# First-image table build: a third input buffer with deeper prefetch, parameter loads and bias folding moved into a scheduled job, and part of the normalising, row-copy and weight work moved to GpSimd

A Trainium2 kernel in Tile, reviewed for correctness before it was run.

## The reference

~~~python
import numpy as np
import jax
import jax.numpy as jnp
def _softmax(x, axis=-1):
    return jax.nn.softmax(x, axis=axis)
def _gelu(x):
    return jax.nn.gelu(x, approximate=True)
def _silu(x):
    return jax.nn.silu(x)
def _sigmoid(x):
    return jax.nn.sigmoid(x)
def _layernorm(x, axis=-1, eps=1e-5):
    m = jnp.mean(x, axis=axis, keepdims=True)
    v = jnp.var(x, axis=axis, keepdims=True)
    return (x - m) / jnp.sqrt(v + eps)
def _scatter_add(tgt, idx, src, axis=0):
    return tgt.at[idx].add(src)
def _segment_sum(src, seg, n):
    return jax.ops.segment_sum(src, seg, n)
kernel_name = 'mk_metaformer_d2_conv_nchw128_67af74'
def setup_inputs(seed: int = 0):
    np.random.seed(seed)
    _w = jnp.asarray
    def _rec_inputs():
        import jax
        import jax.numpy as jnp
        _gk = jax.random.key(seed)
        x = 7.22e-05 + 1 * jax.random.normal(jax.random.fold_in(_gk, 1), (4, 128, 128, 128), jnp.float32)
        return x
    x = _rec_inputs()
    def _L0_conv_setup():
        import jax, jax.numpy as jnp
        import numpy as np
        from jax import lax
        K = 3
        PAD = 1
        def _offset_conv(x, w_off):
            return lax.conv_general_dilated(x, w_off, window_strides=(1, 1), padding=((PAD, PAD), (PAD, PAD)), dimension_numbers=('NCHW', 'OIHW', 'NCHW'))
        def _bilinear_gather(x, py, px):
            B, C, H, W = x.shape
            y0 = jnp.floor(py)
            x0 = jnp.floor(px)
            y1 = y0 + 1.0
            x1 = x0 + 1.0
            wy1 = py - y0
            wy0 = 1.0 - wy1
            wx1 = px - x0
            wx0 = 1.0 - wx1
            def corner(iy, ix, w):
                valid = (iy >= 0) & (iy <= H - 1) & (ix >= 0) & (ix <= W - 1)
                iyc = jnp.clip(iy, 0, H - 1).astype(jnp.int32)
                ixc = jnp.clip(ix, 0, W - 1).astype(jnp.int32)
                g = jax.vmap(lambda img, yy, xx: img[:, yy, xx])(x, iyc, ixc)
                return g * (w * valid.astype(x.dtype))[:, None]
            return corner(y0, x0, wy0 * wx0) + corner(y0, x1, wy0 * wx1) + corner(y1, x0, wy1 * wx0) + corner(y1, x1, wy1 * wx1)
        def _deform_forward(x, w_off, w_conv):
            B, C, H, W = x.shape
            offset = _offset_conv(x, w_off)
            Ho, Wo = (offset.shape[2], offset.shape[3])
            off = offset.reshape(B, K * K, 2, Ho, Wo)
            dy, dx = (off[:, :, 0], off[:, :, 1])
            ky, kx = jnp.meshgrid(jnp.arange(K), jnp.arange(K), indexing='ij')
            base_y = (jnp.arange(Ho) - PAD)[None, :, None] + ky.reshape(-1)[:, None, None]
            base_x = (jnp.arange(Wo) - PAD)[None, None, :] + kx.reshape(-1)[:, None, None]
            py = base_y.astype(x.dtype)[None] + dy
            px = base_x.astype(x.dtype)[None] + dx
            sampled = _bilinear_gather(x, py, px)
            O = w_conv.shape[0]
            return jnp.einsum('bckhw,ock->bohw', sampled, w_conv.reshape(O, C, K * K))
        key = jax.random.key(seed)
        k1, k2, k3 = jax.random.split(key, 3)
        B, C, H, W, O = (4, 128, 128, 128, 128)
        x = jax.random.normal(k1, (B, C, H, W), dtype=jnp.float32)
        w_off = jax.random.normal(k2, (2 * K * K, C, K, K), dtype=jnp.float32) * 0.01
        w_conv = jax.random.normal(k3, (O, C, K, K), dtype=jnp.float32) * 0.05
        return {'x': x, 'w_off': w_off, 'w_conv': w_conv}
    _L0_conv_all = _L0_conv_setup()
    _L0_conv_in = {k: v for k, v in _L0_conv_all.items() if k in ('w_off', 'w_conv', )}
    del _L0_conv_all
    def _L0_ffn_setup():
        import jax, jax.numpy as jnp
        import numpy as np
        B, N, D, C, E, K = (8, 8192, 128, 128, 8, 2)
        key = jax.random.key(seed)
        k0, k1, k2 = jax.random.split(key, 3)
        x = jax.random.normal(k0, (B, N, D), dtype=jnp.float32)
        router_w = jax.random.normal(k1, (D, E), dtype=jnp.float32) * 0.05
        router_b = jnp.zeros((E,), dtype=jnp.float32)
        expert_w = jax.random.normal(k2, (E, D, C), dtype=jnp.float32) * (1.0 / np.sqrt(D))
        expert_b = jnp.zeros((E, C), dtype=jnp.float32)
        return {'x': x, 'router_w': router_w, 'router_b': router_b, 'expert_w': expert_w, 'expert_b': expert_b}
    _L0_ffn_all = _L0_ffn_setup()
    _L0_ffn_in = {k: v for k, v in _L0_ffn_all.items() if k in ('router_w', 'router_b', 'expert_w', 'expert_b', )}
    del _L0_ffn_all
    def _L1_conv_setup():
        import jax, jax.numpy as jnp
        import numpy as np
        B, CIN, COUT, H, W = (8, 128, 128, 128, 128)
        key = jax.random.key(seed)
        kx, ka, kb = jax.random.split(key, 3)
        x = jax.random.normal(kx, (B, CIN, H, W), dtype=jnp.float32)
        alphas = jax.random.normal(ka, (COUT, CIN), dtype=jnp.float32)
        betas = jax.random.normal(kb, (COUT, CIN), dtype=jnp.float32)
        return {'x': x, 'alphas': alphas, 'betas': betas}
    _L1_conv_all = _L1_conv_setup()
    _L1_conv_in = {k: v for k, v in _L1_conv_all.items() if k in ('alphas', 'betas', )}
    del _L1_conv_all
    def _L1_ffn_setup():
        import jax, jax.numpy as jnp
        import numpy as np
        B, S, D, E, H, O, K = (512, 2048, 128, 64, 512, 128, 8)
        key = jax.random.key(seed)
        k0, k1, k2, k3 = jax.random.split(key, 4)
        x = jax.random.normal(k0, (B, S, D), dtype=jnp.float32)
        gate_w = jax.random.normal(k1, (E, D), dtype=jnp.float32) * (1.0 / np.sqrt(D))
        gate_b = jnp.zeros((E,), dtype=jnp.float32)
        weight1 = jax.random.uniform(k2, (E, D + 1, H), dtype=jnp.float32, minval=-1.0, maxval=1.0) * (1.0 / np.sqrt(D + 1))
        weight2 = jax.random.uniform(k3, (E, H + 1, O), dtype=jnp.float32, minval=-1.0, maxval=1.0) * (1.0 / np.sqrt(H + 1))
        return {'x': x, 'gate_w': gate_w, 'gate_b': gate_b, 'weight1': weight1, 'weight2': weight2}
    _L1_ffn_all = _L1_ffn_setup()
    _L1_ffn_in = {k: v for k, v in _L1_ffn_all.items() if k in ('gate_w', 'gate_b', 'weight1', 'weight2', )}
    del _L1_ffn_all
    return {
        "x": x,
        "L0_conv_w_off": _L0_conv_in["w_off"],
        "L0_conv_w_conv": _L0_conv_in["w_conv"],
        "L0_ffn_router_w": _L0_ffn_in["router_w"],
        "L0_ffn_router_b": _L0_ffn_in["router_b"],
        "L0_ffn_expert_w": _L0_ffn_in["expert_w"],
        "L0_ffn_expert_b": _L0_ffn_in["expert_b"],
        "L1_conv_alphas": _L1_conv_in["alphas"],
        "L1_conv_betas": _L1_conv_in["betas"],
        "L1_ffn_gate_w": _L1_ffn_in["gate_w"],
        "L1_ffn_gate_b": _L1_ffn_in["gate_b"],
        "L1_ffn_weight1": _L1_ffn_in["weight1"],
        "L1_ffn_weight2": _L1_ffn_in["weight2"],
    }
def reference(x, L0_conv_w_off, L0_conv_w_conv, L0_ffn_router_w, L0_ffn_router_b, L0_ffn_expert_w, L0_ffn_expert_b, L1_conv_alphas, L1_conv_betas, L1_ffn_gate_w, L1_ffn_gate_b, L1_ffn_weight1, L1_ffn_weight2):
    import jax
    import jax.numpy as jnp
    def _L0_conv_ref(x, w_off, w_conv):
        import jax, jax.numpy as jnp
        import numpy as np
        from jax import lax
        K = 3
        PAD = 1
        def _offset_conv(x, w_off):
            return lax.conv_general_dilated(x, w_off, window_strides=(1, 1), padding=((PAD, PAD), (PAD, PAD)), dimension_numbers=('NCHW', 'OIHW', 'NCHW'))
        def _bilinear_gather(x, py, px):
            B, C, H, W = x.shape
            y0 = jnp.floor(py)
            x0 = jnp.floor(px)
            y1 = y0 + 1.0
            x1 = x0 + 1.0
            wy1 = py - y0
            wy0 = 1.0 - wy1
            wx1 = px - x0
            wx0 = 1.0 - wx1
            def corner(iy, ix, w):
                valid = (iy >= 0) & (iy <= H - 1) & (ix >= 0) & (ix <= W - 1)
                iyc = jnp.clip(iy, 0, H - 1).astype(jnp.int32)
                ixc = jnp.clip(ix, 0, W - 1).astype(jnp.int32)
                g = jax.vmap(lambda img, yy, xx: img[:, yy, xx])(x, iyc, ixc)
                return g * (w * valid.astype(x.dtype))[:, None]
            return corner(y0, x0, wy0 * wx0) + corner(y0, x1, wy0 * wx1) + corner(y1, x0, wy1 * wx0) + corner(y1, x1, wy1 * wx1)
        def _deform_forward(x, w_off, w_conv):
            B, C, H, W = x.shape
            offset = _offset_conv(x, w_off)
            Ho, Wo = (offset.shape[2], offset.shape[3])
            off = offset.reshape(B, K * K, 2, Ho, Wo)
            dy, dx = (off[:, :, 0], off[:, :, 1])
            ky, kx = jnp.meshgrid(jnp.arange(K), jnp.arange(K), indexing='ij')
            base_y = (jnp.arange(Ho) - PAD)[None, :, None] + ky.reshape(-1)[:, None, None]
            base_x = (jnp.arange(Wo) - PAD)[None, None, :] + kx.reshape(-1)[:, None, None]
            py = base_y.astype(x.dtype)[None] + dy
            px = base_x.astype(x.dtype)[None] + dx
            sampled = _bilinear_gather(x, py, px)
            O = w_conv.shape[0]
            return jnp.einsum('bckhw,ock->bohw', sampled, w_conv.reshape(O, C, K * K))
        return _deform_forward(x, w_off, w_conv)
    def _L0_ffn_ref(x, router_w, router_b, expert_w, expert_b):
        import jax, jax.numpy as jnp
        import numpy as np
        B, N, D, C, E, K = (8, 8192, 128, 128, 8, 2)
        router_probs = jax.nn.softmax(x @ router_w + router_b, axis=-1)
        top_p, top_i = jax.lax.top_k(router_probs, K)
        top_p = top_p / jnp.sum(top_p, axis=-1, keepdims=True)
        expert_out = jnp.einsum('bnd,edc->bnec', x, expert_w) + expert_b
        gathered = jnp.take_along_axis(expert_out, top_i[..., None], axis=2)
        return jnp.einsum('bnk,bnkc->bnc', top_p, gathered)
    def _L1_conv_ref(x, alphas, betas):
        import jax, jax.numpy as jnp
        import numpy as np
        B, CIN, COUT, H, W = (8, 128, 128, 128, 128)
        x_fft = jnp.fft.fft2(x, axes=(-2, -1))
        re, im = (x_fft.real, x_fft.imag)
        new_real = jnp.einsum('oi,bihw->bohw', alphas, re) + jnp.einsum('oi,bihw->bohw', betas, im)
        new_imag = jnp.einsum('oi,bihw->bohw', betas, re) - jnp.einsum('oi,bihw->bohw', alphas, im)
        y = jnp.fft.ifft2(new_real + 1j * new_imag, axes=(-2, -1))
        return jnp.real(y).astype(jnp.float32)
    def _L1_ffn_ref(x, gate_w, gate_b, weight1, weight2):
        import jax, jax.numpy as jnp
        import numpy as np
        B, S, D, E, H, O, K = (512, 2048, 128, 64, 512, 128, 8)
        Bn, Sn, Dn = x.shape
        logits = jnp.einsum('bsd,ed->bse', x, gate_w) + gate_b
        probs = jax.nn.softmax(logits, axis=1)
        vals, idx = jax.lax.top_k(probs.transpose(0, 2, 1), K)
        topv = vals.transpose(0, 2, 1)
        topi = idx.transpose(0, 2, 1)
        flat_idx = topi.reshape(Bn, K * E)
        gathered = jnp.take_along_axis(x, flat_idx[:, :, None], axis=1)
        gathered = gathered.reshape(Bn, K, E, Dn)
        pooled = jnp.einsum('bked,bke->bed', gathered, topv)
        ones = jnp.ones((E, Bn, 1), dtype=x.dtype)
        h = jnp.concatenate([pooled.transpose(1, 0, 2), ones], axis=-1)
        h = jax.nn.gelu(jnp.einsum('ebd,edh->ebh', h, weight1), approximate=False)
        h = jnp.concatenate([h, ones], axis=-1)
        out = jnp.einsum('ebh,eho->ebo', h, weight2)
        out = out.transpose(1, 0, 2)
        weighted = jnp.einsum('beo,bke->bkeo', out, topv).reshape(Bn, K * E, O)
        outputs = jnp.zeros((Bn, Sn, O), dtype=x.dtype)
        outputs = outputs.at[jnp.arange(Bn)[:, None], flat_idx].add(weighted)
        return outputs
    def _gn(v, G=32, eps=1e-5):
        B_, C_, H_, W_ = v.shape
        g = v.reshape(B_, G, C_ // G, H_, W_)
        m = jnp.mean(g, axis=(2, 3, 4), keepdims=True)
        s = jnp.var(g, axis=(2, 3, 4), keepdims=True)
        return ((g - m) / jnp.sqrt(s + eps)).reshape(v.shape)
    def _ln_c(v, eps=1e-6):
        m = jnp.mean(v, axis=1, keepdims=True)
        s = jnp.var(v, axis=1, keepdims=True)
        return (v - m) / jnp.sqrt(s + eps)
    def _ln_t(v, eps=1e-5):
        m = jnp.mean(v, axis=-1, keepdims=True)
        s = jnp.var(v, axis=-1, keepdims=True)
        return (v - m) / jnp.sqrt(s + eps)
    def _to_tokens(v):
        B_, C_, H_, W_ = v.shape
        return v.reshape(B_, C_, H_ * W_).transpose(0, 2, 1)
    def _from_tokens(t, like):
        B_, C_, H_, W_ = like.shape
        return t.transpose(0, 2, 1).reshape(B_, C_, H_, W_)
    x = x + _L0_conv_ref(_ln_c(x), L0_conv_w_off, L0_conv_w_conv)
    t = _to_tokens(x)
    t = t + _L0_ffn_ref(_ln_t(t), L0_ffn_router_w, L0_ffn_router_b, L0_ffn_expert_w, L0_ffn_expert_b)
    x = _from_tokens(t, x)
    x = x + _L1_conv_ref(_ln_c(x), L1_conv_alphas, L1_conv_betas)
    t = _to_tokens(x)
    t = t + _L1_ffn_ref(_ln_t(t), L1_ffn_gate_w, L1_ffn_gate_b, L1_ffn_weight1, L1_ffn_weight2)
    x = _from_tokens(t, x)
    return x
_drawn_inputs = setup_inputs
def setup_inputs(seed=0):
    import zlib
    import numpy as np
    out = dict(_drawn_inputs(seed))
    spreads = {'L0_ffn_router_b': (0.0, 0.1), 'L0_ffn_expert_b': (0.0, 0.1), 'L1_ffn_gate_b': (0.0, 0.1)}
    factors = {'L1_conv_betas': 8.0, 'L1_ffn_gate_w': 8.0, 'L1_ffn_weight1': 8.0, 'L1_ffn_weight2': 8.0}
    for name, (base, spread) in spreads.items():
        noise = np.random.default_rng([zlib.crc32(name.encode()), seed]).standard_normal(out[name].shape)
        drawn = base * np.exp(spread * noise) if base else spread * noise
        out[name] = jnp.asarray(drawn.astype(out[name].dtype))
    for name, factor in factors.items():
        out[name] = (out[name] * factor).astype(out[name].dtype)
    return out
~~~

## The kernel before

This version passed the check below.

Parts that the change does not touch are left out, as marked.

~~~python
from contextlib import ExitStack
import concourse.bass as bass
import concourse.tile as tile
from concourse import mybir
from concourse.masks import make_identity
from concourse._compat import with_exitstack
F32 = mybir.dt.float32
I32 = mybir.dt.int32
U32 = mybir.dt.uint32
AF = mybir.ActivationFunctionType
ALU = mybir.AluOpType
AX = mybir.AxisListType
PSUM = bass.MemoryType.PSUM
DRAM = bass.MemoryType.DRAM
P = 128
NB = 4
NTOK = P * P
E0 = 8
E1 = 64
RUNS = 64
HID = 512
NJ = HID // P
TOPK = 8
KEPT = TOPK // 2
EC = 4
NC = E1 // EC
LATE = NB - 1
TAPS = 9
EPS_C = 1e-6
EPS_T = 1e-5
RB = 8
CB = 16
TW = P + 1
TC = P + 2
OWN = 9
LEFT = (
# ... lines 37 to 43 left out
AHEAD = 6
HOP = 3
FIRST = 3
BANKS = 6
AFTER = 11
SPACE = 13
BLOCK = 84
FILL = "fill"
DONE = "done"
# ... lines 53 to 66 left out
class Turns:
# ... lines 68 to 73 left out
    def start(self, job, wait=0, later=False):
        self.jobs.append([job, self.slot + wait, False, later])
    def resume(self, one):
        what = next(one[0], DONE)
# ... lines 78 to 98 left out
def row_groups():
# ... lines 100 to 104 left out
    return groups
def runs_of(runs, first, step):
    if len({n for _, _, n in runs}) > 1:
        return [(slice(s, s + n), first(y, n)) for s, y, n in runs]
# ... lines 109 to 118 left out
def metaformer_kernel(
# ... lines 120 to 122 left out
    w_off: bass.AP,
    w_conv: bass.AP,
    router_w: bass.AP,
    router_b: bass.AP,
    expert_w: bass.AP,
    expert_b: bass.AP,
    alphas: bass.AP,
    gate_w: bass.AP,
    gate_b: bass.AP,
    weight1: bass.AP,
    weight2: bass.AP,
    out: bass.AP,
):
    nc = tc.nc
    out_cm = out.rearrange("b c h w -> b c (h w)")
    const = ctx.enter_context(tc.tile_pool(name="const", bufs=1))
    dram = ctx.enter_context(tc.tile_pool(name="dram", bufs=1, space=DRAM))
    ident = const.tile([P, P], F32, name="ident")
    make_identity(nc, ident)
    eps_c = const.tile([P, 1], F32, name="eps_c")
    nc.vector.memset(eps_c, EPS_C)
    eps_t = const.tile([P, 1], F32, name="eps_t")
    nc.vector.memset(eps_t, EPS_T)
    x2_d = [dram.tile([NTOK, P], F32, name=f"x2_d{b}") for b in range(NB)]
    def x2_cols(b):
        return x2_d[b].rearrange("(x y) c -> x (y c)", y=P)
    best = [const.tile([P, RUNS, TOPK], F32, name=f"best{i}") for i in range(2)]
    best_at = [const.tile([P, RUNS, TOPK], U32, name=f"best_at{i}") for i in range(2)]
    nmax = [const.tile([P, P // 4], F32, name=f"nmax{i}") for i in range(2)]
    esum = [const.tile([P, P // 4], F32, name=f"esum{i}") for i in range(2)]
    iota = const.tile([P, RUNS * TOPK], F32, name="iota")
    token = [const.tile([P, KEPT], F32, name=f"token{b}") for b in range(NB)]
    index = [const.tile([P, KEPT], I32, name=f"index{b}") for b in range(NB)]
    val = [const.tile([P, KEPT], F32, name=f"val{b}") for b in range(NB)]
    with ExitStack() as main:
        wts = main.enter_context(tc.tile_pool(name="wts", bufs=1))
        phase_a, sampling = (main.enter_context(ExitStack()) for _ in range(2))
        pa = phase_a.enter_context(tc.tile_pool(name="pa", bufs=2, side="right"))
        pt = phase_a.enter_context(tc.tile_pool(name="pt", bufs=1, side="right"))
        pb = main.enter_context(tc.tile_pool(name="pb", bufs=2))
        pw = sampling.enter_context(tc.tile_pool(name="pw", bufs=2))
        pg = sampling.enter_context(tc.tile_pool(name="pg", bufs=AHEAD))
        p_x = main.enter_context(tc.tile_pool(name="p_x", bufs=BANKS, space=PSUM))
        p_s = main.enter_context(tc.tile_pool(name="p_s", bufs=1, space=PSUM))
        tabs = main.enter_context(tc.tile_pool(name="tabs", bufs=2, space=DRAM))
        def bank(shape, name):
            return p_x.tile(shape, F32, name=name, tag="bank")
        eng = Engines(tc)
        turns = Turns()
        sums = p_s.tile([P, 4, P], F32, name="sums")
        small = p_s.tile([P, HID], F32, name="small")
        w = 2 * 4 * 4 * TAPS
        spread = small[:, 0:w].rearrange("p (i s k) -> p i s k", i=2, s=4)
        router = small[:, w : w + 2 * 4 * E0].rearrange("p (i s e) -> p i s e", i=2, s=4)
        class Image:
            def __init__(self, b):
                self.b = b
                self.table = tabs.tile([TW * TC, 2 * P], F32, name=f"table{b}", tag="table")
                self.grid = self.table.rearrange("(i j) e -> i j e", j=TC)
                self.index = pw.tile([P, P, TAPS], I32, name=f"index{b}", tag="index")
                self.weight = {}
                self.xc = {}
                self.z = {}
                self.tails = {}
                self.read = self.normed = self.continued = self.sent = 0
                self.offsets = self.placed = self.known = 0
                self.left = 0
                self.direct = P // RB
                self.rooms = {}
            def room(self, q):
                return pw.tile(
                    [P, CB, TAPS, 4],
                    F32,
                    name=f"weight{self.b}_{q}",
                    tag="weight",
                    bufs=3 * P // CB // 2,
                )
            def load(self, t):
                self.xc[t] = pa.tile([P, RB, P], F32, name="xc", tag="xc")
                eng.sync.dma_start(
                    out=self.xc[t], in_=x[self.b, :, t * RB : (t + 1) * RB, :]
                )
            def border(self):
                eng.sync.dma_start(
                    out=self.grid[0:P, 0 : TC : TC - 1, :],
                    in_=zeros.unsqueeze(1).to_broadcast([P, 2, 2 * P]),
                )
                eng.sync.dma_start(
                    out=self.grid[P:TW, 0 : TC : TC - 1, :],
                    in_=zeros[0:1].unsqueeze(1).to_broadcast([1, 2, 2 * P]),
                )
        first = Image(0)
        first.direct = AFTER
        for i in range(P // CB // 2):
            for q in (P // CB // 2 - 1 - i, P // CB // 2 + i):
                first.rooms[q] = first.room(q)
        first.load(0)
        first.load(1)
        woff_sb = wts.tile([P, 3, P // 2], F32, name="woff_sb")
        nc.vector.memset(woff_sb, 0.0)
        nc.sync.dma_start(out=woff_sb[:, :, 0 : 6 * TAPS], in_=w_off)
        wconv_sb = wts.tile([P, TAPS, P], F32, name="wconv_sb")
        nc.sync.dma_start(out=wconv_sb, in_=w_conv)
        rw_sb = wts.tile([P, E0], F32, name="rw_sb")
        nc.sync.dma_start(out=rw_sb, in_=router_w)
        rb_bc = wts.tile([P, E0], F32, name="rb_bc")
        nc.sync.dma_start(out=rb_bc, in_=router_b.unsqueeze(0).to_broadcast([P, E0]))
        ew_sb = wts.tile([P, E0, P], F32, name="ew_sb")
        nc.sync.dma_start(out=ew_sb, in_=expert_w.rearrange("e d c -> d e c"))
        zeros = wts.tile([P, 2 * P], F32, name="zeros")
        nc.vector.memset(zeros, 0.0)
        pads = [wts.tile([P, 4, P + 2], F32, name=f"pad{i}") for i in range(4)]
        for pad in pads:
            nc.vector.memset(pad, 0.0)
        flat_pads = [pad.rearrange("p y x -> p (y x)")[:, 0:HID].unsqueeze(1) for pad in pads]
        aT_sb = wts.tile([P, P], F32, name="aT_sb")
        nc.sync.dma_start(out=aT_sb, in_=alphas)
        gwT_sb = wts.tile([P, 2 * E1], F32, name="gwT_sb")
        gb_sb = wts.tile([P, 1], F32, name="gb_sb")
        for h in range(2):
            nc.sync.dma_start(out=gwT_sb[:, h * E1 : (h + 1) * E1], in_=gate_w)
            nc.sync.dma_start(out=gb_sb[h * E1 : (h + 1) * E1], in_=gate_b.unsqueeze(1))
        blank = wts.tile([P, P], F32, name="blank")
        nc.vector.memset(blank, 0.0)
        flip = wts.tile([P, P], F32, name="flip")
        nc.gpsimd.memset(flip, 0.0)
        for base in (0, -P):
            nc.gpsimd.affine_select(
                out=flip,
                in_=flip,
# ... lines 253 to 258 left out
        iota_i = pb.tile([P, RUNS * TOPK], I32, name="iota_i", tag="junk", bufs=1)
        nc.gpsimd.iota(iota_i, pattern=[[1, RUNS * TOPK]], base=0, channel_multiplier=0)
        nc.vector.tensor_copy(iota, iota_i)
        by_i = wts.tile([P, CB, 3, 3], I32, name="by_i")
        nc.gpsimd.iota(by_i, pattern=[[1, CB], [1, 3], [0, 3]], base=0, channel_multiplier=0)
        by = wts.tile([P, CB, TAPS], F32, name="by")
        nc.vector.tensor_copy(by, by_i.rearrange("p y a b -> p y (a b)"))
        bx_i = wts.tile([P, 3, 3], I32, name="bx_i")
        nc.gpsimd.iota(bx_i, pattern=[[0, 3], [1, 3]], base=0, channel_multiplier=1)
        bx = wts.tile([P, TAPS], F32, name="bx")
        nc.vector.tensor_copy(bx, bx_i.rearrange("p a b -> p (a b)"))
        e_i = wts.tile([P, E0], I32, name="e_i")
        nc.gpsimd.iota(e_i, pattern=[[1, E0]], base=0, channel_multiplier=0)
        e_f = wts.tile([P, E0], F32, name="e_f")
        nc.vector.tensor_copy(e_f, e_i)
        def stats_tile(pool, n, tag):
            return pool.tile([P, n, 2], F32, name=f"{tag}_mv", tag=f"{tag}_mv")
        def stats(pool, rows, mv, tag):
            n = len(rows)
            st = pool.tile([P, n, 6], F32, name=f"{tag}_st", tag=f"{tag}_st", bufs=1 if n > 2 else 2)
# ... lines 279 to 284 left out
        def scales(pool, mv, n, eps, tag):
            r = pool.tile([P, n], F32, name=f"{tag}_rs", tag=f"{tag}_rs")
# ... lines 287 to 290 left out
            nb = pool.tile([P, n], F32, name=f"{tag}_nb", tag=f"{tag}_nb")
            eng.vector.scalar_tensor_tensor(nb, mv[:, :, 0], -1.0, r, ALU.mult, ALU.mult)
            return r, nb
        def normalise(src, dst, n, rn):
            r, nb = rn
            for i in range(n):
                eng.scalar.activation(
                    dst(i), src(i), AF.Identity, bias=nb[:, i : i + 1], scale=r[:, i : i + 1]
                )
        def transposes(src, n, by=None):
            tr = bank([P, n, P], "tr")
            for i in range(n):
                if by is None:
                    eng.tensor.transpose(tr[:, i, :], src(i), ident)
                else:
                    eng.tensor.matmul(
                        tr[:, i, :], lhsT=src(i), rhs=by, is_transpose=True, start=True, stop=True
                    )
            return tr
        centre = pb.tile([P, P], F32, name="centre", tag="junk", bufs=1)
        eng.vector.tensor_scalar(centre, ident, -1.0 / P, None, ALU.add)
        def with_bias(w, bias):
            pw_c = bank(list(w.shape), "centred")
            eng.tensor.matmul(pw_c, lhsT=centre, rhs=w, start=True, stop=True)
            eng.vector.scalar_tensor_tensor(w, bias, 1.0 / P, pw_c, ALU.mult, ALU.add)
        with_bias(rw_sb, rb_bc)
        for h in range(2):
            eb_bc = pb.tile([P, 4, P], F32, name="eb_bc", tag="lq")
            eng.sync.dma_start(
                out=eb_bc,
                in_=expert_b[4 * h : 4 * h + 4].unsqueeze(0).to_broadcast([P, 4, P]),
            )
            with_bias(ew_sb[:, 4 * h : 4 * h + 4, :], eb_bc)
        def padding(t, h, row, read, padded):
            yield FILL
            tr = transposes(row, 4)
            read.append(h)
            yield turns.hop
            eng.scalar.copy(pads[(2 * t + h) % 4][:, :, 1 : P + 1], tr)
            padded.append(h)
        def offsets(im, t, padded):
            while len(padded) < 2:
                yield 1
            yield 1
            yield FILL
            po = bank([P, 4, P], "po")
            for k in range(3):
# ... lines 338 to 346 left out
            os = pa.tile([P, 4, P], F32, name="os", tag="os", bufs=1)
            eng.scalar.copy(os, po)
            yield 1
            q, i0 = divmod(RB * t, CB)
            while im.offsets < t or im.placed < q - 1:
                yield 1
            im.offsets = t + 1
            yield FILL
            tr = bank([P, 4, 2, P // 2], "tr")
            for i in range(4):
# ... lines 357 to 360 left out
            if i0 == 0:
                im.z[q] = pa.tile([P, CB + 2, 6 * TAPS], F32, name=f"z{im.b}_{q}", tag="z")
                if q == 0:
                    eng.vector.memset(im.z[q][:, 0, :], 0.0)
                else:
                    eng.scalar.copy(im.z[q - 1][:, CB + 1, :], tr[:, 0, 0, 0 : 6 * TAPS])
            eng.scalar.copy(
                im.z[q][:, 1 + i0 : 1 + i0 + RB, :].rearrange("p (h i) o -> p h i o", h=2),
                tr[:, :, :, 0 : 6 * TAPS].rearrange("p i h o -> p h i o"),
            )
            if i0 == 0 and q > 0:
                eng.scalar.copy(im.z[q][:, 0, :], im.z[q - 1][:, CB, :])
                turns.start(positions(im, q - 1), 1)
            if RB * t + RB == P:
                eng.vector.memset(im.z[q][:, CB + 1, :], 0.0)
                turns.start(positions(im, q), 1)
        def again(im, t):
            xc = pa.tile([P, RB, P], F32, name="xc", tag="xc")
            eng.sync.dma_start(
                out=xc,
                in_=im.grid[t * RB : (t + 1) * RB, 1 : P + 1, P : 2 * P].rearrange("i x c -> x i c"),
            )
            yield 2
            padded = []
            for h in range(2):
                turns.start(padding(t, h, lambda i, h=h: xc[:, 4 * h + i, :], [], padded))
            yield from offsets(im, t, padded)
        def block(im, t):
            while im.continued < t - 1 or im.sent < t - 1 or im.read < 2 * t:
                yield 1
            last = t == P // RB
            ent = pa.tile([P, RB + 1, P], F32, name=f"ent{im.b}_{t}", tag="ent")
            if t == 0:
                eng.vector.memset(ent[:, 0, :], 0.0)
            if last:
                eng.vector.memset(ent[:, 1, :], 0.0)
            else:
                if t == 0 and 0 not in im.xc:
                    im.load(0)
                xc = im.xc.pop(t)
                if (t + 1) * RB < P and t + 1 not in im.xc:
                    im.load(t + 1)
            im.tails[t] = ent[:, RB, :]
            halves, padded = [], []
            def half(h):
                yield FILL
                tr = transposes(lambda i: xc[:, 4 * h + i, :], 4)
                im.read += 1
                yield turns.hop
                raw = pa.tile([P, 4, P], F32, name="raw", tag="raw")
                eng.scalar.copy(raw, tr)
                yield 1
                mv = stats_tile(pa, 4, "a")
                for i in range(0, 4, 2):
                    yield from stats(pa, [raw[:, i + j, :] for j in range(2)], mv[:, i : i + 2], "a")
                    if i == 0 and turns.hop > 1:
                        yield 1
                yield 1
                rn = yield from scales(pa, mv, 4, eps_c, "a")
                yield 1
                if turns.hop == 1:
                    r, nb = rn
                    for i in range(1, 4, 2):
                        eng.vector.tensor_scalar(
                            ent[:, 1 + 4 * h + i, :],
                            raw[:, i, :],
                            r[:, i : i + 1],
                            nb[:, i : i + 1],
                            ALU.mult,
                            ALU.add,
                        )
                    even = r[:, 0:4:2], nb[:, 0:4:2]
                    normalise(
                        lambda i: raw[:, 2 * i, :], lambda i: ent[:, 1 + 4 * h + 2 * i, :], 2, even
                    )
                else:
                    normalise(
                        lambda i: raw[:, i, :], lambda i: ent[:, 1 + 4 * h + i, :], 4, rn
                    )
                yield 1
                if t < im.direct:
                    yield from padding(t, h, lambda i: ent[:, 1 + 4 * h + i, :], halves, padded)
                else:
                    halves.append(h)
            if not last:
                yield 1
                turns.start(half(0))
                yield turns.hop
                turns.start(half(1))
                if t < im.direct:
                    turns.start(offsets(im, t, padded))
            while im.normed < t:
                yield 1
            if t > 0:
                eng.scalar.copy(ent[:, 0, :], im.tails.pop(t - 1))
                im.continued = t
            while not last and len(halves) < 2:
                yield 1
            im.normed = t + 1
            n = 1 if last else RB
            i0 = t * RB
            yield 1
            pairs = ent[:, 0:2, :].rearrange("p i c -> p (i c)").unsqueeze(1)
            pairs = bass.AP(
                pairs.tensor, pairs.offset, [pairs.ap[0], [P, n], [1, 2 * P]]
            )
            eng.sync.dma_start(
                out=im.grid[i0 : i0 + n, 1 : P + 1, :].rearrange("i x e -> x i e"), in_=pairs
            )
            im.sent = t + 1
            im.left -= 1
        def axis_of(pos, which):
            lo = pt.tile([P, CB, TAPS], F32, name=f"lo{which}", tag=f"lo{which}")
            li = pt.tile([P, CB, TAPS], I32, name=f"li{which}", tag="li")
            up = pt.tile([P, CB, TAPS], F32, name=f"up{which}", tag="up")
            w = pt.tile([P, 2, CB, TAPS], F32, name=f"w{which}", tag=f"w{which}")
            eng.vector.tensor_scalar(pos, pos, 0.0, float(TW), ALU.max, ALU.min)
            yield 0
            eng.vector.tensor_copy(li, pos)
# ... lines 480 to 485 left out
            yield 0
            eng.vector.tensor_scalar(lo, lo, float(TW - 1), None, ALU.min)
            yield 1
            eng.vector.tensor_tensor(w[:, 1], pos, lo, ALU.subtract)
# ... lines 490 to 493 left out
        def positions(im, q):
            while im.known < q:
                yield 1
            rows = slice(q * CB, (q + 1) * CB)
            z = im.z.pop(q).rearrange("p y (a o) -> p y a o", a=3)
            off = pt.tile([P, CB, 2 * TAPS], F32, name="off", tag="off")
            eng.vector.tensor_tensor(off, z[:, 0:CB, 0, :], z[:, 1 : CB + 1, 1, :], ALU.add)
# ... lines 501 to 505 left out
            py = pt.tile([P, CB, TAPS], F32, name="py", tag="py")
# ... lines 507 to 509 left out
            px = pt.tile([P, CB, TAPS], F32, name="px", tag="px")
            eng.vector.tensor_tensor(
                px, off[:, :, :, 1], bx.unsqueeze(1).to_broadcast([P, CB, TAPS]), ALU.add
            )
            yield 1
            ylo, wy = yield from axis_of(py, "y")
            xlo, wx = yield from axis_of(px, "x")
            eng.vector.scalar_tensor_tensor(xlo, ylo, float(TC), xlo, ALU.mult, ALU.add)
            yield 0
            eng.vector.tensor_copy(im.index[:, rows, :], xlo)
            im.weight[q] = im.rooms.pop(q, None) or im.room(q)
            for s in range(4):
                if s % 2 == 0:
                    yield 1
                eng.vector.tensor_tensor(
                    im.weight[q][:, :, :, s], wy[:, s % 2], wx[:, s // 2], ALU.mult
                )
            im.known = q + 1
            im.left -= 1
        def table_of(im, pitch):
            base = turns.slot
            im.left = P // RB + 1 + P // CB
            for t in range(P // RB + 1):
                while turns.slot < base + int(t * pitch):
                    yield 1
                turns.start(block(im, t))
        def later_offsets(im):
            for t in range(im.direct, P // RB):
                turns.start(again(im, t))
                yield SPACE
        class Group:
# ... lines 541 to 544 left out
            def begin(self):
                self.xg = pb.tile([P, 4, P], F32, name="xg", tag="xg")
                for s, rows in runs_of(
                    self.runs,
                    lambda y, n: x[self.b, :, y : y + n, :].rearrange("c y x -> c (y x)"),
                    P,
                ):
                    eng.sync.dma_start(
                        out=self.xg[:, s, :].rearrange("p s x -> p (s x)"), in_=rows
                    )
            def weights(self, parity):
                self.w = spread[:, parity]
                for s, y, n in self.runs:
                    while n:
                        c = min(n, CB - y % CB)
                        w = self.im.weight[y // CB][:, y % CB : y % CB + c]
                        eng.scalar.copy(
                            self.w[:, s : s + c], w.rearrange("p y k s -> p y (k s)")
                        )
                        s, y, n = s + c, y + c, n - c
            def convolved(self, k):
# ... lines 566 to 568 left out
                if k + 1 == FIRST:
# ... lines 570 to 576 left out
                    for s in range(4):
                        eng.tensor.matmul(
                            sums[:, s, :], lhsT=self.xg[:, s, :], rhs=ident, start=False, stop=False
                        )
                for i in range(0 if k + 1 == FIRST else k, k + 1):
                    for s in range(4):
                        eng.tensor.matmul(
                            sums[:, s, :],
                            lhsT=self.sT[i][:, s, :],
                            rhs=wconv_sb[:, i, :],
                            start=False,
                            stop=(i + 1 == TAPS and s == 3),
                        )
                if k + 1 == TAPS:
                    yield turns.hop
                    yield from mixed(self)
        class Chunk:
            def __init__(self, group, k):
                self.group, self.k = group, k
                self.shared = k > 0
            def gather(self):
                self.g = pg.tile([P, 4, 4, P], F32, name="g", tag="g")
                im = self.group.im
                for s, y in enumerate(self.group.rows):
                    eng.gpsimd.indirect_dma_start(
                        out=self.g[:, s].rearrange("p v c -> p (v c)"),
                        out_offset=None,
# ... lines 604 to 608 left out
            def weighted(self):
                n = 3 if self.shared else 4
                g = self.g[:, 0:n]
                w = self.group.w[:, 0:n, 4 * self.k : 4 * self.k + 4]
# ... lines 613 to 634 left out
            def moved(self):
                group = self.group
                group.sT[self.k] = pb.tile([P, 4, P], F32, name="sT", tag="sT", bufs=5)
# ... lines 638 to 640 left out
        def mixed(group):
            b, minus, runs = group.b, group.minus, group.runs
            x1 = pb.tile([P, 4, P], F32, name="x1", tag="x1", bufs=4)
# ... lines 644 to 655 left out
            n1 = pb.tile([P, 4, P], F32, name="n1", tag="norm", bufs=2)
# ... lines 657 to 661 left out
            nT = pb.tile([P, 4, P], F32, name="nT", tag="nT", bufs=3)
# ... lines 663 to 668 left out
            m8 = pb.tile([P, 4, E0], F32, name="m8", tag="m8", bufs=1)
            i8 = pb.tile([P, 4, E0], U32, name="i8", tag="i8", bufs=1)
# ... lines 671 to 673 left out
            share = pb.tile([P, 4, 2], F32, name="share", tag="share")
            e2 = pb.tile([P, 4], F32, name="e2", tag="e2")
# ... lines 676 to 683 left out
            ix = pb.tile([P, 4, 2], F32, name="ix", tag="ix")
# ... lines 685 to 692 left out
            oh = pb.tile([P, 4, 2, E0], F32, name="oh", tag="oh", bufs=1)
# ... lines 694 to 707 left out
            gate = pb.tile([P, 4, E0], F32, name="gate", tag="gate")
# ... lines 709 to 729 left out
            for n in range(8):
# ... lines 731 to 738 left out
                if s % 2 and turns.hop == 1:
                    part = own.tile([P, 4, P], F32, name="part", tag="part", bufs=2)
# ... lines 741 to 775 left out
            xn1 = pb.tile([P, 4, P], F32, name="xn1", tag="norm", bufs=2)
# ... lines 777 to 781 left out
            xfT = pb.tile([P, 4, P], F32, name="xfT", tag="xfT", bufs=1)
# ... lines 783 to 791 left out
            x2 = pb.tile([P, 4, P], F32, name="x2", tag="x2", bufs=2)
# ... lines 793 to 802 left out
            tn2 = pb.tile([P, 4, P], F32, name="tn2", tag="norm", bufs=2)
# ... lines 804 to 808 left out
            tn2T = pb.tile([P, 4, P], F32, name="tn2T", tag="tn2T", bufs=1)
# ... lines 810 to 818 left out
            lq = pb.tile([P, 4, P], F32, name="lq", tag="lq")
# ... lines 820 to 845 left out
        def chosen(b):
            p = b % 2
            small = lambda name, n=KEPT, dtype=F32: pb.tile([P, n], dtype, name=name, tag=name, bufs=1)
# ... lines 849 to 867 left out
            for k in range(KEPT):
                junk = pb.tile([P, RUNS * TOPK], F32, name="junk", tag="junk", bufs=1)
# ... lines 870 to 907 left out
        class Weights:
            def __init__(self, room):
                self.room, self.tiles, self.loaded, self.begun = room, {}, 0, {}
            def there(self, i):
                return i in self.tiles and turns.slot >= self.begun[i] + 6
            def load(self, upto):
                while self.loaded < min(upto, 2 * NC):
                    self.begun[self.loaded] = turns.slot
# ... lines 916 to 933 left out
        class Experts:
            def __init__(self, bs, weights, depth, pace):
                self.bs, self.weights, self.depth, self.pace = bs, weights, depth, pace
                m = self.m = len(bs)
                self.given = late.tile([P, E1 * m + 32], F32, name="given", tag="given", bufs=1)
                eng.vector.memset(self.given, 0.0)
                self.units = late.tile([P, NJ, E1 * m + 32], F32, name="units", tag="units", bufs=1)
                eng.vector.memset(self.units[:, :, E1 * m :], 0.0)
                self.outT = late.tile([P, m, 2, E1], F32, name="outT", tag="outT", bufs=1)
# ... lines 943 to 953 left out
            def taken(self, b):
# ... lines 955 to 957 left out
                tok = self.tok[b] = late.tile([P, KEPT, P], F32, name=f"tok{b}", tag=f"tok{b % LATE}", bufs=1)
# ... lines 959 to 972 left out
                tn = late.tile([P, KEPT, P], F32, name="tn", tag="two", bufs=3)
# ... lines 974 to 978 left out
                sum4 = late.tile([P, P], F32, name="sum4", tag="one")
# ... lines 980 to 993 left out
                share = self.share[b] = late.tile(
                    [P, KEPT, P], F32, name=f"share{b}", tag=f"share{b % LATE}", bufs=1
                )
                for k in range(KEPT):
                    wide = late.tile([P, P], F32, name="wide", tag="one")
# ... lines 999 to 1004 left out
                    same = late.tile([P, P, KEPT], F32, name="same", tag="two", bufs=3)
# ... lines 1006 to 1015 left out
            def network(self):
# ... lines 1017 to 1019 left out
                def first_layer(c):
# ... lines 1021 to 1036 left out
                    hidden = late.tile([P, HID], F32, name="hidden", tag="two", bufs=3)
# ... lines 1038 to 1057 left out
                def second_layer(c):
# ... lines 1059 to 1076 left out
                    outs = late.tile([P, 2, P], F32, name="outs", tag="two", bufs=3)
# ... lines 1078 to 1116 left out
            def give(self, b):
# ... lines 1118 to 1124 left out
                outs = late.tile([P, P], F32, name="outs", tag="one")
# ... lines 1126 to 1148 left out
            def sent(self, tiles):
                def load(b, t):
                    xt = self.part()
                    eng.sync.dma_start(
# ... lines 1153 to 1194 left out
        class Ending(Experts):
            def network(self):
# ... lines 1197 to 1200 left out
                alone = [late.tile([P, NC // 2, EC, 32], F32, name="w", tag="w", bufs=4) for _ in range(2)]
# ... lines 1202 to 1219 left out
                for c in range(NC):
                    w1 = weights.tiles.pop(c)
                    for e in range(EC):
                        eng.tensor.matmul(
# ... lines 1224 to 1228 left out
                        )
                    weights.load(c + 1 + self.depth)
                    yield 1
                hidden = late.tile([P, HID], F32, name="hidden", tag="two", bufs=3)
                eng.scalar.copy(hidden, sums.rearrange("p s c -> p (s c)"))
                yield FILL
                tr = bank([P, NJ, EC, 32], "trh")
                for j in range(NJ):
# ... lines 1237 to 1241 left out
                yield turns.hop
                some = self.units[:, :, 0:E1]
                eng.vector.tensor_tensor(
                    some.rearrange("p j (c e) -> p j c e", e=EC),
# ... lines 1246 to 1251 left out
                def outputs(c):
                    po = bank([P, 4, P], "po2")
                    for i in range(4):
                        while NC + c + i not in weights.tiles:
                            yield 1
                        w2 = weights.tiles.pop(NC + c + i)
                        for j in range(NJ):
                            for e in range(EC):
# ... lines 1260 to 1266 left out
                                )
                        weights.load(NC + c + i + 1 + self.depth)
                    yield 1
                    outs = late.tile([P, 4, P], F32, name="outs", tag="two", bufs=3)
                    eng.scalar.copy(outs, po)
                    yield 1
                    yield FILL
                    pt2 = bank([P, 4, EC, 32], "pt2")
                    for i in range(4):
# ... lines 1276 to 1280 left out
                    for h in range(2):
# ... lines 1282 to 1286 left out
                        )
                    done.append(c)
                for c in range(0, NC, 4):
                    turns.start(outputs(c), later=True)
# ... lines 1291 to 1294 left out
                while len(done) < 5:
                    yield 1
                tiles = [(b, t) for t in range(P // RB)]
                for i in range(self.streams):
                    turns.start(self.sent(tiles[i :: self.streams]), later=True)
        groups = row_groups()
        orders = [groups[::-1]] + [groups] * (NB - 1)
        slots = len(groups) * TAPS
        total = NB * slots
        images = {0: first}
        first.border()
        turns.start(table_of(first, pitch=5))
        while turns.jobs:
            turns.steps()
            turns.fills(0)
            turns.slot += 1
        def ahead():
            for i in range(OWN + 2):
                ending.weights.load(i + 1)
                yield 3
        def biases():
            for whole, bias, to, n in (
                (HID, weight1[:, P, :], b1T, NJ),
                (P, weight2[:, HID, :], b2T.unsqueeze(1), 1),
            ):
                rows = late.tile([E1, whole], F32, name="rows", tag="two", bufs=3)
                eng.sync.dma_start(out=rows, in_=bias)
                yield 3
                yield FILL
                pbt = bank([P, n, E1], "pbt")
                for j in range(n):
                    eng.tensor.transpose(
                        pbt[:, j, :],
                        rows.rearrange("e (p j) -> e j p", j=n)[:, j, :],
                        ident[:E1, :E1],
                    )
                yield turns.hop
                eng.vector.tensor_copy(to, pbt)
        def in_turn():
            for b in range(NB):
                for number, (rows_of, minus, runs) in enumerate(orders[b]):
                    im = images[b]
                    if im.sent <= P // RB or not im.weight.keys() >= {y // CB for y in rows_of}:
                        raise ValueError("a table is late")
                    group = Group(images[b], number, rows_of, minus, runs)
# ... lines 1340 to 1350 left out
        while n < total + 3 or turns.jobs:
            turns.slot = start + 2 * n
            b, k = divmod(n, slots)
            if n == 0:
                turns.start(later_offsets(first))
            lag = 0 if b else SPACE * (P // RB - AFTER + 2)
            if k == (lag + 1) // 2 and b + 1 < NB:
                images[b + 1] = Image(b + 1)
                images[b + 1].border()
                pitch = (2 * (slots - AHEAD) - BLOCK - lag) / (P // RB)
                turns.start(table_of(images[b + 1], pitch))
            if n + 1 < total:
                chunk[n + 1].weighted()
            turns.steps()
            if n + 1 < total and chunk[n + 1].shared:
                chunk[n + 1].weighted_too()
            if 0 <= n < total:
# ... lines 1368 to 1373 left out
            turns.steps()
            if n >= 0 and n + 3 < total and (n + 3) % TAPS == 0:
                chunk[n + 3].group.weights((n + 3) // TAPS % 2)
            turns.fills(0)
            if n == LATE * slots:
                phase_a.close()
                late = main.enter_context(tc.tile_pool(name="late", bufs=2, side="right"))
                b1T = late.tile([P, NJ, E1], F32, name="b1T", tag="b1T", bufs=1)
                b2T = late.tile([P, E1], F32, name="b2T", tag="b2T", bufs=1)
                turns.start(biases(), later=True)
                part = lambda: late.tile([P, 2, HID], F32, name="w", tag="w", bufs=4)
                rooms = [[part(), part()], [part(), part()], flat_pads]
                rooms.append([pw.tile([P, 2, HID], F32, name="w", tag="index")])
                for _ in range(2):
                    rooms[-1].append(
                        pw.tile([P, 1, HID], F32, name="w", tag="weight", bufs=3 * P // CB // 2)
                    )
                middle = Experts(range(LATE), Weights(lambda i: rooms[i % 4]), 4, 3)
                middle.part = part
                middle.streams = 2
# ... lines 1394 to 1400 left out
            if n == total + 1:
                turns.hop = 1
                sampling.close()
                own = main.enter_context(tc.tile_pool(name="own", bufs=OWN))
# ... lines 1405 to 1410 left out
                def room(i):
                    i %= OWN + 3 + len(LEFT)
                    if i < OWN:
                        return own.tile([P, EC, HID], F32, name="w", tag="w")
                    i -= OWN
                    if i == 1:
                        return [
                            pool.tile([P, 1, HID], F32, name="w", tag=tag, bufs=1)
# ... lines 1419 to 1422 left out
                    return [
                        pb.tile([P, one[1], HID], F32, name="w", tag=one[0], bufs=one[2])
# ... lines 1425 to 1429 left out
                ending.part = lambda: own.tile([P, 2, HID], F32, name="w", tag="w")
# ... lines 1431 to 1434 left out
def kernel(**inputs):
# ... lines 1436 to 1456 left out
    for name, a in given.items():
        a = np.ascontiguousarray(a)
        arrays[f"in_{name}"] = a
        args.append(
            nc.dram_tensor(
# ... lines 1462 to 1464 left out
    args.append(nc.dram_tensor("out_0", (NB, P, P, P), F32, kind="ExternalOutput").ap())
# ... lines 1466 to 1470 left out
~~~

## The change

The opening phase, which builds the first image's gather table before any sampling can start, should get shorter. Image rows are prefetched two blocks ahead through a third `xc` buffer. Weights that are not needed yet are loaded by a `parameters()` job started 40 slots in, so the first image rows and `w_off` are at the front of the DMA traffic. While `turns.hop == 1`, GpSimd takes three of every four normalised rows, the carried row copy and the bilinear weight products, which frees VectorE and ScalarE.

~~~diff
--- before.py
+++ after.py
@@ -197,9 +197,9 @@
                     tag="weight",
                     bufs=3 * P // CB // 2,
                 )
             def load(self, t):
-                self.xc[t] = pa.tile([P, RB, P], F32, name="xc", tag="xc")
+                self.xc[t] = pa.tile([P, RB, P], F32, name="xc", tag="xc", bufs=3)
                 eng.sync.dma_start(
                     out=self.xc[t], in_=x[self.b, :, t * RB : (t + 1) * RB, :]
                 )
             def border(self):
@@ -215,34 +215,26 @@
         first.direct = AFTER
         for i in range(P // CB // 2):
             for q in (P // CB // 2 - 1 - i, P // CB // 2 + i):
                 first.rooms[q] = first.room(q)
-        first.load(0)
-        first.load(1)
+        for t in range(3):
+            first.load(t)
         woff_sb = wts.tile([P, 3, P // 2], F32, name="woff_sb")
         nc.vector.memset(woff_sb, 0.0)
         nc.sync.dma_start(out=woff_sb[:, :, 0 : 6 * TAPS], in_=w_off)
         wconv_sb = wts.tile([P, TAPS, P], F32, name="wconv_sb")
-        nc.sync.dma_start(out=wconv_sb, in_=w_conv)
         rw_sb = wts.tile([P, E0], F32, name="rw_sb")
-        nc.sync.dma_start(out=rw_sb, in_=router_w)
         rb_bc = wts.tile([P, E0], F32, name="rb_bc")
-        nc.sync.dma_start(out=rb_bc, in_=router_b.unsqueeze(0).to_broadcast([P, E0]))
         ew_sb = wts.tile([P, E0, P], F32, name="ew_sb")
-        nc.sync.dma_start(out=ew_sb, in_=expert_w.rearrange("e d c -> d e c"))
         zeros = wts.tile([P, 2 * P], F32, name="zeros")
         nc.vector.memset(zeros, 0.0)
         pads = [wts.tile([P, 4, P + 2], F32, name=f"pad{i}") for i in range(4)]
         for pad in pads:
             nc.vector.memset(pad, 0.0)
         flat_pads = [pad.rearrange("p y x -> p (y x)")[:, 0:HID].unsqueeze(1) for pad in pads]
         aT_sb = wts.tile([P, P], F32, name="aT_sb")
-        nc.sync.dma_start(out=aT_sb, in_=alphas)
         gwT_sb = wts.tile([P, 2 * E1], F32, name="gwT_sb")
         gb_sb = wts.tile([P, 1], F32, name="gb_sb")
-        for h in range(2):
-            nc.sync.dma_start(out=gwT_sb[:, h * E1 : (h + 1) * E1], in_=gate_w)
-            nc.sync.dma_start(out=gb_sb[h * E1 : (h + 1) * E1], in_=gate_b.unsqueeze(1))
         blank = wts.tile([P, P], F32, name="blank")
         nc.vector.memset(blank, 0.0)
         flip = wts.tile([P, P], F32, name="flip")
         nc.gpsimd.memset(flip, 0.0)
@@ -309,19 +301,35 @@
             return tr
         centre = pb.tile([P, P], F32, name="centre", tag="junk", bufs=1)
         eng.vector.tensor_scalar(centre, ident, -1.0 / P, None, ALU.add)
         def with_bias(w, bias):
+            yield FILL
             pw_c = bank(list(w.shape), "centred")
             eng.tensor.matmul(pw_c, lhsT=centre, rhs=w, start=True, stop=True)
+            yield turns.hop
             eng.vector.scalar_tensor_tensor(w, bias, 1.0 / P, pw_c, ALU.mult, ALU.add)
-        with_bias(rw_sb, rb_bc)
-        for h in range(2):
-            eb_bc = pb.tile([P, 4, P], F32, name="eb_bc", tag="lq")
-            eng.sync.dma_start(
-                out=eb_bc,
-                in_=expert_b[4 * h : 4 * h + 4].unsqueeze(0).to_broadcast([P, 4, P]),
-            )
-            with_bias(ew_sb[:, 4 * h : 4 * h + 4, :], eb_bc)
+            yield 1
+        def parameters():
+            eng.sync.dma_start(out=ew_sb, in_=expert_w.rearrange("e d c -> d e c"))
+            eng.sync.dma_start(out=rw_sb, in_=router_w)
+            eng.sync.dma_start(out=rb_bc, in_=router_b.unsqueeze(0).to_broadcast([P, E0]))
+            biases = []
+            for h in range(2):
+                biases.append(pb.tile([P, 4, P], F32, name="eb_bc", tag="lq"))
+                eng.sync.dma_start(
+                    out=biases[h],
+                    in_=expert_b[4 * h : 4 * h + 4].unsqueeze(0).to_broadcast([P, 4, P]),
+                )
+            yield 5
+            eng.sync.dma_start(out=wconv_sb, in_=w_conv)
+            eng.sync.dma_start(out=aT_sb, in_=alphas)
+            for h in range(2):
+                eng.sync.dma_start(out=gwT_sb[:, h * E1 : (h + 1) * E1], in_=gate_w)
+                eng.sync.dma_start(out=gb_sb[h * E1 : (h + 1) * E1], in_=gate_b.unsqueeze(1))
+            yield 5
+            yield from with_bias(rw_sb, rb_bc)
+            for h in range(2):
+                yield from with_bias(ew_sb[:, 4 * h : 4 * h + 4, :], biases[h])
         def padding(t, h, row, read, padded):
             yield FILL
             tr = transposes(row, 4)
             read.append(h)
@@ -374,9 +382,9 @@
             if RB * t + RB == P:
                 eng.vector.memset(im.z[q][:, CB + 1, :], 0.0)
                 turns.start(positions(im, q), 1)
         def again(im, t):
-            xc = pa.tile([P, RB, P], F32, name="xc", tag="xc")
+            xc = pa.tile([P, RB, P], F32, name="xc", tag="xc", bufs=3)
             eng.sync.dma_start(
                 out=xc,
                 in_=im.grid[t * RB : (t + 1) * RB, 1 : P + 1, P : 2 * P].rearrange("i x c -> x i c"),
             )
@@ -397,10 +405,11 @@
             else:
                 if t == 0 and 0 not in im.xc:
                     im.load(0)
                 xc = im.xc.pop(t)
-                if (t + 1) * RB < P and t + 1 not in im.xc:
-                    im.load(t + 1)
+                for ahead in range(t + 1, min(t + (3 if turns.hop == 1 else 2), P // RB)):
+                    if ahead not in im.xc:
+                        im.load(ahead)
             im.tails[t] = ent[:, RB, :]
             halves, padded = [], []
             def half(h):
                 yield FILL
@@ -419,21 +428,18 @@
                 rn = yield from scales(pa, mv, 4, eps_c, "a")
                 yield 1
                 if turns.hop == 1:
                     r, nb = rn
-                    for i in range(1, 4, 2):
-                        eng.vector.tensor_scalar(
+                    for i in range(1, 4):
+                        eng.gpsimd.tensor_scalar(
                             ent[:, 1 + 4 * h + i, :],
                             raw[:, i, :],
                             r[:, i : i + 1],
                             nb[:, i : i + 1],
                             ALU.mult,
                             ALU.add,
                         )
-                    even = r[:, 0:4:2], nb[:, 0:4:2]
-                    normalise(
-                        lambda i: raw[:, 2 * i, :], lambda i: ent[:, 1 + 4 * h + 2 * i, :], 2, even
-                    )
+                    normalise(lambda i: raw[:, i, :], lambda i: ent[:, 1 + 4 * h + i, :], 1, rn)
                 else:
                     normalise(
                         lambda i: raw[:, i, :], lambda i: ent[:, 1 + 4 * h + i, :], 4, rn
                     )
@@ -451,9 +457,10 @@
                     turns.start(offsets(im, t, padded))
             while im.normed < t:
                 yield 1
             if t > 0:
-                eng.scalar.copy(ent[:, 0, :], im.tails.pop(t - 1))
+                copied = eng.gpsimd.tensor_copy if turns.hop == 1 else eng.scalar.copy
+                copied(ent[:, 0, :], im.tails.pop(t - 1))
                 im.continued = t
             while not last and len(halves) < 2:
                 yield 1
             im.normed = t + 1
@@ -520,9 +527,9 @@
             im.weight[q] = im.rooms.pop(q, None) or im.room(q)
             for s in range(4):
                 if s % 2 == 0:
                     yield 1
-                eng.vector.tensor_tensor(
+                (eng.gpsimd if turns.hop == 1 else eng.vector).tensor_tensor(
                     im.weight[q][:, :, :, s], wy[:, s % 2], wx[:, s // 2], ALU.mult
                 )
             im.known = q + 1
             im.left -= 1
@@ -1303,8 +1310,9 @@
         total = NB * slots
         images = {0: first}
         first.border()
         turns.start(table_of(first, pitch=5))
+        turns.start(parameters(), 40)
         while turns.jobs:
             turns.steps()
             turns.fills(0)
             turns.slot += 1
~~~

## The check

The check is the build for the chip, then a run in the instruction-level simulator with its race detector on. The run must end, and the outputs must be finite and agree with the reference within bounds. The ways it can end:

A. it passes
B. a data race: two accesses to the same memory (SBUF, PSUM or DRAM) that nothing orders, a PSUM bank conflict among them
C. a semaphore race: a wait that different increments can meet, or an increment or clear that is not ordered with a wait and can change what the wait sees
D. deadlock or hang: instructions wait on each other for ever, whether the build finds the cycle, the simulator stops, or the run times out
E. NaN or inf turns up in an output or on the way
F. wrong values: finite, but they differ from the reference by more than the check allows
G. a read of memory that was never written or still holds another tile's data, or an access out of bounds
H. the build refuses the kernel: no space, an operand or instruction that the hardware rules do not allow, or a check of the builder such as low-precision accumulation
I. the chip stops the program with an error

## The review, before the run

**SBUF space (least trusted).** A third `xc` costs RB·P·4 = 4096 bytes per partition.
- `pa` becomes about 35.8 KB: 12288 for `xc`, 2048 `os`, 7808 `z`, 9216 `ent`, 4096 `raw`, and about 320 for statistics.
- `pt` is 6912, so the right side needs about 42.7 KB.
- `const`, `wts`, `pb`, `pw` and `pg` are unchanged. They come to about 167.1 KB plus the small tiles of `pb`.
- `late` later occupies the same side beside the same pools. Its visible tags are `w` 16384, `b1T`/`b2T` 1280, `given` 896, `units` 3584, `outT` 1536, three `tok` 6144, `two` 6144, `one` 1024 and three `share` 6144, which sum to 43136.
- That fitted in the passing version and exceeds the new `pa`+`pt` by some 450 bytes. The Trainium skill's SBUF page puts usable space near 208 KiB, and, taken roughly, the new total of about 210.8 KB plus small tiles also agrees with that.

The margin is thin, but it holds. Both allocations of tag `xc` say `bufs=3`.

**`xc` reuse.** Three tiles are loaded up front. Block t loads t+2 into the slot of t−1.
- Block t starts only after `im.read < 2 * t` is false, so both halves of t−1 have emitted their transposes. The DMA therefore waits only on work already issued.
- `range(t + 1, min(t + 3, 16))` never loads row 16, and `not in im.xc` prevents a double load.
- At the larger hop only t+1 is loaded. `again` then shares three slots where two sufficed.

**`ent`.** Rows are now written by ScalarE (i=0) and GpSimd (i=1..3), and row 0 by `copied`.
- The source `im.tails.pop(t - 1)` is row 8 of the previous tile. It is emitted before `im.normed` reaches t.
- The two slots remain guarded by `im.continued < t - 1 or im.sent < t - 1`. Tile orders the table DMA after the GpSimd writers.
- The yields in `half` and `block` are unchanged, so the lifetimes of `raw`, `r` and `nb` in emission order do not move.

**Bilinear weights.** `wy` and `wx` sit in single-buffer tags. The next `positions` waits on `im.known < q`, and `im.known` is set after all four products are emitted. First writes of tag `weight` keep their order, within 12 slots.

**GpSimd legality.** All operands are fp32 in SBUF; none is in PSUM. `raw`, `r`, `nb`, `ent`, `wy`, `wx` and `im.weight` all come from SBUF pools. Mult/add with `[P,1]` scalars and a strided output are ordinary forms. Each instruction works partition by partition, so no core reads another core's partitions. `eng.gpsimd` already existed for the gathers.

**Deferred parameters.** `turns.start(parameters(), 40)` runs inside `while turns.jobs:`, and that loop does not end until the job has finished. `wconv_sb`, `rw_sb`, `ew_sb`, `aT_sb`, `gwT_sb` and `gb_sb` are therefore loaded before the sampling loop issues a read.
- `woff_sb`, which is needed at once, is still loaded early.
- `with_bias` is now a generator, and every visible call uses `yield from`.
- Two `eb_bc` tiles fit the two `lq` slots, and no other `lq` tile is live yet.
- `centre` keeps the single `junk` slot; the next `junk` user is `chosen`, much later.

**PSUM.** Each `pw_c` takes one of six rotating banks, with `start=True, stop=True`, and is read one hop later by VectorE. With `sums` and `small` that is eight banks. Three extra fills around slot 50 could shift other fills by a slot if fills are rationed, but no new tile spans a wait on later work.

**Names.** `ahead` in `block` and `biases` in `parameters` are local. They do not disturb the outer functions of those names.

**Numerics.** Multiply then add in fp32 was already used for odd rows on VectorE. Products and copies are unchanged. A near-tied expert or token choice could move by a rounding step, which is a small risk.

**Semaphores.** All are generated by Tile; none is hand written.

Chances: A 87%, B 2%, C 1%, D 3%, E 0.5%, F 2%, G 1%, H 3%, I 0.5%.

Forecast: A.

## The result

The version passed the check. It also gave the right result on a Trainium2 chip.

## Which parts matter

Each of these was run through the same check:

- the change without its part at lines 201 to 220 (from `self.xc[t] = pa.tile([P, RB, P], F32, name="xc", tag="xc")`) of the kernel before: was refused by the build ("AssertionError: In a pool, same tags must have the same bufs, align_bytes and offset, but bufs 3 != 2 or align_bytes 32 != 32 or offset None != None for xc /   line 1382, in metaformer_kernel: turns.steps() /   line 87, in steps: ready = [one for one in ready if one[1] <= self.slot and not one[2] and self.resume(one)]")
- the change without its part at lines 225 to 244 (from `nc.sync.dma_start(out=wconv_sb, in_=w_conv)`) of the kernel before: passed the check

## Why

The version passed, and two runs with a part left out bear on why.

**One buffer count for the tag `xc`.** `xc` is allocated in `load` and in `again`, and both now say `bufs=3`. The run without the part at lines 201 to 220 left `load` at the pool's default of 2 while `again` still asked for 3. The build refused it: "In a pool, same tags must have the same bufs, align_bytes and offset, but bufs 3 != 2". That slip stops the build and cannot reach the data. The run does not show how a two-block prefetch would behave with two buffers everywhere (not run).

**Reuse of the third buffer.** At hop 1, block t loads up to t+2. With three slots, that is the slot of t−1. The block first waits on `im.read < 2 * t`, so both halves of t−1 have emitted their transposes. Tile orders the DMA after those reads. `if ahead not in im.xc` stops a second load of the same rows, and the bound `P // RB` stops a load past row block 15.

**Parameters loaded late.** `turns.start(parameters(), 40)` comes before `while turns.jobs:`, which drains every job before the sampling loop starts. Inside the job, the loads of `rw_sb`, `rb_bc`, `ew_sb` and the two `eb_bc` tiles come before `with_bias`. The run that kept the early loads as well (lines 225 to 244) passed. Removing them is therefore not needed for correctness; with them kept, the same bytes are merely loaded twice, still before the fold. A reload after `with_bias` would overwrite the folded bias and give wrong values (not run). A plain call of `with_bias`, now a generator, would emit nothing (not run).

**Rows shared by two engines.** At hop 1, rows 1 to 8 of `ent` in blocks 0 to 15 come from ScalarE and GpSimd. The carried row reads `im.tails.pop(t - 1)`, which is row 8, written by GpSimd for h=1, i=3. `while im.normed < t` keeps the copy after that write in code order, and Tile supplies the wait. A copy emitted before it would read a row not yet written (not run). In every block but the last, the table DMA follows the writers of rows 1 to 8, since the block waits for two entries in `halves`; row 0 is written earlier in the same code.

**Bilinear weights.** `wy` and `wx` have one buffer each. `im.known < q` holds the next `positions` until all four products are emitted.

**Space.** The enlarged `pa` and `pt` need about 42,700 bytes. The visible tags of `late`, which later takes the right side beside the same pools, sum to 43,136 and fitted before. The pass confirms that everything fits, but not by how much.

**Numerics.** The moved work is still fp32 multiply, add and copy. The pass shows the result within bounds. It does not show whether GpSimd agrees bit for bit with VectorE, or with ScalarE, which computed row i=2 and the carried copy before, nor whether the opening phase became shorter.

## On a chip

The kernel also gave the right result on a Trainium2 chip. One thing a chip run bears on is stale reads between consecutive GpSimd instructions: the Trainium skill's GPSIMD Engine Reference says that program order does not make the eight cores wait for one another. Nothing shown here says whether the simulator would catch such a read. By the code, the moved operations read and write the same partitions, so no core needs another core's output.

## The review in hindsight

The forecast was right. The line that matters most is "Both allocations of tag `xc` say `bufs=3`", because the run that broke this agreement was refused by the build. The slot count for block t against t−1, and the drain of `while turns.jobs:` before sampling, closed the next two doubts from lines in the code.

One weak step: "the new total of about 210.8 KB plus small tiles also agrees with that". The 210.8 KB in it is about 1 KB more than 167.1 KB and 42.7 KB make, the 167.1 KB is given without its sum, and the small `pb` tiles are not counted against the remainder. The comparison with `late` is what carries the space argument. It rests on visible tags and on the fact that the version before passed.

## What to carry to other kernels

When a pool tag gains a buffer, find every `tile()` call with that tag and give each the same `bufs`; the build refuses a mismatch. For a deeper prefetch, work out whose slot the new load takes and find the line that holds the load until that tile's readers have been emitted. When loads move into a later job, check that every load comes before any in-place update of the same tile, and that the job is drained before the first reader. For work moved to GpSimd, check that no operand is in PSUM, which the Trainium skill's PSUM page rules out, and that no instruction reads partitions another core has just written without a wait on the writer's completion.
